# DLRM top tower: embedding lookup, pairwise dot products, three dense layers

A Trainium2 kernel in raw Bass, and a series of changes to it. Each change is traced through the code, then its result is given.

The kernel runs 2048 samples as eight units of 256. For 12 tables the vector engine builds one-hot matrices and the tensor engine multiplies them with table rows held in SBUF as a high and a low part; the other 20 tables are gathered by Pool and transposed on the tensor engine. The scalar and vector engines collect both kinds of result from the two banks of `vecs_ps` into `vecs`, `gram` forms all pairwise dot products in `prods_ps`, and three dense layers follow. At start-up the ids are transposed into `idt_ps`, a view of `prods_ps`, then copied to `ids_t`, stored to `ids_scratch` and broadcast into `ids_wide`, while W1 is staged in `w1_stage`, which shares its bytes with `rows[1]` and part of `prods`. Each engine has its own instruction stream, and only counted semaphores order the streams against each other.

## The inputs

The reference program's inputs, by name, type and shape:

~~~text
dense_ctx: float32 [2048, 16]
ids: int32 [2048, 32]
tbl_0: float32 [1250, 64]
tbl_1: float32 [1250, 64]
tbl_2: float32 [1250, 64]
tbl_3: float32 [12500, 64]
tbl_4: float32 [125000, 64]
tbl_5: float32 [1250, 64]
tbl_6: float32 [125000, 64]
tbl_7: float32 [1000, 64]
tbl_8: float32 [1000, 64]
tbl_9: float32 [1000, 64]
tbl_10: float32 [125000, 64]
tbl_11: float32 [1000, 64]
tbl_12: float32 [1000, 64]
tbl_13: float32 [1250, 64]
tbl_14: float32 [1250, 64]
tbl_15: float32 [1000, 64]
tbl_16: float32 [1250, 64]
tbl_17: float32 [1000, 64]
tbl_18: float32 [1000, 64]
tbl_19: float32 [12500, 64]
tbl_20: float32 [1000, 64]
tbl_21: float32 [1250, 64]
tbl_22: float32 [1000, 64]
tbl_23: float32 [1250, 64]
tbl_24: float32 [1000, 64]
tbl_25: float32 [1000, 64]
tbl_26: float32 [12500, 64]
tbl_27: float32 [1000, 64]
tbl_28: float32 [1000, 64]
tbl_29: float32 [1250, 64]
tbl_30: float32 [1250, 64]
tbl_31: float32 [1250, 64]
W_top1: float32 [512, 512]
b_top1: float32 [512]
W_top2: float32 [512, 256]
b_top2: float32 [256]
W_top3: float32 [256, 1]
~~~

## The kernel

This version passes the check below.

~~~python
from contextlib import ExitStack
import concourse.bass as bass
from concourse import mybir
F32 = mybir.dt.float32
F32R = mybir.dt.float32r
F16 = mybir.dt.float16
I32 = mybir.dt.int32
ALU = mybir.AluOpType
ACT = mybir.ActivationFunctionType
BATCH, FIELDS, DIM, CTX = 2048, 32, 64, 16
P = 128
UNIT = 2 * P
UNITS = BATCH // UNIT
SELECTED = [7, 8, 9, 11, 12, 15, 17, 18, 20, 22, 24, 25]
GATHERED = [f for f in range(FIELDS) if f not in SELECTED]
N_SEL, N_GAT = len(SELECTED), len(GATHERED)
KROWS = 125
PARTS = 2
RING = 4
SEL_BANK = 2
STAGES = N_SEL // SEL_BANK
GAT_BANK = 4
Q = 4
CH = FIELDS // Q
ROUNDS = 2
PER_ROUND = 32 // ROUNDS
H1, H2 = 512, 256
J1, J2 = H1 // P, H2 // P
def grouped(fields, size):
    return [fields[i:i + size] for i in range(0, len(fields), size)]
def runs(fields):
    out, i = [], 0
    while i < len(fields):
        k = i + 1
        step = fields[k] - fields[i] if k < len(fields) else 1
        while k < len(fields) and fields[k] - fields[k - 1] == step:
            k += 1
        out.append((i, fields[i], step, k - i))
        i = k
    return out
SEL_GROUPS, GAT_GROUPS = grouped(SELECTED, SEL_BANK), grouped(GATHERED, GAT_BANK)
NS = len(SEL_GROUPS)
NG = len(GAT_GROUPS) + 1
GROUPS = NS + NG
AHEAD = RING // SEL_BANK
assert GROUPS % 2 == 0 or UNITS % 2 == 0
def pair_row(n, m):
    return n * (2 * FIELDS - 1 - n) // 2 + m - n - 1
W1_LOADS = 1 + sum(((n + 1) % CH > 0) + (-(-(n + 1) // CH) < Q) for n in range(FIELDS - 1))
def bank_of(b, g):
    return (b * GROUPS + g) % 2
def dlrm_tower_kernel(nc, dense_ctx, ids, tables, w1, b1, w2, b2, w3, out):
    chunks = [tables[f].shape[0] // KROWS for f in SELECTED]
    first_chunk = [sum(chunks[:i]) for i in range(N_SEL)]
    most = max(chunks)
    stage_chunks = [(first_chunk[SEL_BANK * g], sum(chunks[SEL_BANK * g:SEL_BANK * (g + 1)])) for g in range(STAGES)]
    with ExitStack() as ctx:
        def sb(name, shape, dt):
            return ctx.enter_context(nc.sbuf_tensor(name, shape, dt))
        def psum(name, shape, dt):
            return ctx.enter_context(nc.psum_tensor(name, shape, dt))
        def sem(name):
            return ctx.enter_context(nc.semaphore(name))
        ident = sb("ident", [P, P], F32)
        row_ids = {c: sb(f"row_ids{c}", [P, c], F32) for c in sorted(set(chunks))}
        ids_sel = sb("ids_sel", [P, BATCH // P, N_SEL], F32)
        ids_t = sb("ids_t", [N_SEL, BATCH], F16)
        ids_unit = [sb(f"ids_unit{b}", [P, 2, FIELDS], I32) for b in range(2)]
        ctx_unit = [sb(f"ctx_unit{b}", [P, 2, 32], F32) for b in range(2)]
        ids_wide = [sb(f"ids_wide{b}", [P, N_SEL, UNIT], F16) for b in range(2)]
        tabs = sb("tabs", [KROWS, sum(chunks), PARTS, DIM], F32R)
        onehot = [sb(f"onehot{r}", [KROWS, most, UNIT], F32R) for r in range(RING)]
        rows0 = sb("rows0", [P, N_GAT, 2, DIM], F32)
        rows1_prods = sb("rows1_prods", [P, N_GAT * 2 * DIM + CH * UNIT], F32)
        rows = [rows0[:], rows1_prods[:, 0:N_GAT * 2 * DIM].rearrange("p (k h d) -> p k h d", k=N_GAT, h=2)]
        prods = rows1_prods[:, N_GAT * 2 * DIM:].rearrange("p (c s) -> p c s", c=CH)
        moved = [sb(f"moved{b}", [P, SEL_BANK, P], F32) for b in range(2)]
        vecs = sb("vecs", [P, P, FIELDS], F32)
        prods_hi = sb("prods_hi", [P, CH, UNIT], F32R)
        prods_lo = sb("prods_lo", [P, CH, UNIT], F32R)
        w1_hi = sb("w1_hi", [P, CH, H1], F32R)
        w1_lo = sb("w1_lo", [P, CH, H1], F32R)
        w2_sb = sb("w2_sb", [P, J1, H2], F32)
        w3_sb = sb("w3_sb", [P, J2], F32)
        b1_sb = sb("b1_sb", [P, J1], F32)
        b2_sb = sb("b2_sb", [P, J2], F32)
        h1 = sb("h1", [P, J1, UNIT], F32)
        h2_ids = sb("h2_ids", [P, 4 * UNIT], F32)
        h2 = h2_ids[:, 0:J2 * UNIT].rearrange("p (j s) -> p j s", j=J2)
        ids_all = h2_ids[:, J2 * UNIT:].bitcast(I32).rearrange("p (t f) -> p t f", f=FIELDS)
        y = [sb(f"y{b}", [1, UNIT], F32) for b in range(2)]
        w1_stage = rows1_prods[:, 0:CH * H1].rearrange("p (c j) -> p c j", c=CH)
        stage = [h1[0:KROWS].rearrange("p j s -> p (j s)").rearrange("p (k d) -> p k d", d=DIM),
                 h2_ids[0:KROWS].rearrange("p (k d) -> p k d", d=DIM)]
        assert max(k for _, k in stage_chunks) * DIM <= J1 * UNIT
        vecs_ps = psum("vecs_ps", [P, 2, 512], F32)
        prods_ps = psum("prods_ps", [P, ROUNDS, 2, PER_ROUND, FIELDS], F32)
        h1_ps = psum("h1_ps", [P, J1, UNIT], F32)
        h2_ps = prods_ps[:, 0, 0, :, :].rearrange("p i m -> p (i m)").rearrange("p (j s) -> p j s", j=J2)
        y_ps = prods_ps[0:1, 0, 1, 0:UNIT // FIELDS, :].rearrange("p i m -> p (i m)")
        idt_ps = prods_ps[0:N_SEL].rearrange("p r h i m -> p (r h i m)")
        def sel_bank(bank):
            return vecs_ps[:, bank, :].rearrange("p (k h s) -> p k h s", k=SEL_BANK, h=2)
        def gat_bank(bank):
            return vecs_ps[:, bank, :].rearrange("p (k s) -> p k s", k=GAT_BANK)
        def of_round(t, r):
            return t.rearrange("p c (x i) -> p c x i", i=32)[:, :, :, PER_ROUND * r:PER_ROUND * (r + 1)]
        ids_scratch = nc.dram_tensor("ids_scratch", (N_SEL, BATCH), F16, kind="Internal").ap()
        ids_all_in = sem("ids_all_in")
        ids_in = [sem(f"ids_in{b}") for b in range(2)]
        ctx_in = [sem(f"ctx_in{b}") for b in range(2)]
        wide_in = [sem(f"wide_in{b}") for b in range(2)]
        stage_in = [sem(f"stage_in{b}") for b in range(2)]
        scratch_out = sem("scratch_out")
        w1_in = sem("w1_in")
        w_in = sem("w_in")
        rows_in = [sem(f"rows_in{b}") for b in range(2)]
        y_out = [sem(f"y_out{b}") for b in range(2)]
        ident_zero = sem("ident_zero")
        ident_ready = sem("ident_ready")
        row_ids_ready = sem("row_ids_ready")
        w1_zero = sem("w1_zero")
        ctx_zero = sem("ctx_zero")
        ids_float = sem("ids_float")
        ids_turned = sem("ids_turned")
        ids_t_ready = sem("ids_t_ready")
        tabs_hi_ready = sem("tabs_hi_ready")
        tabs_ready = sem("tabs_ready")
        w1_hi_ready = sem("w1_hi_ready")
        w1_ready = sem("w1_ready")
        onehot_ready = sem("onehot_ready")
        first_used = sem("first_used")
        group_full = sem("group_full")
        moved_ready = sem("moved_ready")
        sel_emptied = sem("sel_emptied")
        gat_emptied = sem("gat_emptied")
        gram_full = sem("gram_full")
        prods_step = sem("prods_step")
        hi_ready = sem("hi_ready")
        lo_ready = sem("lo_ready")
        h1_full = sem("h1_full")
        h1_ready = sem("h1_ready")
        h2_full = sem("h2_full")
        h2_ready = sem("h2_ready")
        y_full = sem("y_full")
        y_free = sem("y_free")
        y_ready = sem("y_ready")
        passed = {e: sem(f"passed_{e}") for e in ("pe", "pool", "sp")}
        block = ctx.enter_context(nc.Block())
        @block.sync
        def _(sp):
            def load_unit(n, b):
                sp.dma_start(ids_unit[b][:], ids[bass.ds(n * UNIT, UNIT), :].rearrange("(h p) f -> p h f", p=P))\
                  .then_inc(ids_in[b], 16)
                sp.dma_start(ctx_unit[b][:, :, 0:CTX],
                             dense_ctx[bass.ds(n * UNIT, UNIT), :].rearrange("(h p) f -> p h f", p=P))\
                  .then_inc(ctx_in[b], 16)
            def load_wide(n, b):
                sp.dma_start(ids_wide[b][:], ids_scratch[:, bass.ds(n * UNIT, UNIT)].partition_broadcast(P))\
                  .then_inc(wide_in[b], 16)
            def load_w1(n):
                q = (n + 1) // CH
                m = n + 1
                if m % CH:
                    sp.dma_start(w1_stage[32 * q + n:32 * q + n + 1, m - CH * q:CH, :],
                                 w1[pair_row(n, m):pair_row(n, m) + CH * (q + 1) - m, :]
                                 .rearrange("(a k) j -> a k j", a=1)).then_inc(w1_in, 16)
                    q += 1
                if q < Q:
                    m = CH * q
                    sp.dma_start(w1_stage[32 * q + n:P:32, :, :],
                                 w1[pair_row(n, m):pair_row(n, m) + CH * (Q - q), :]
                                 .rearrange("(q k) j -> q k j", k=CH)).then_inc(w1_in, 16)
            sp.sem_inc(y_free, 2)
            sp.dma_start(ids_all, ids.rearrange("(t p) f -> p t f", p=P)).then_inc(ids_all_in, 16)
            sp.wait_ge(ctx_zero, 2)
            load_unit(0, 0)
            sp.wait_ge(w1_zero, 1)
            sp.dma_start(w1_stage[0:CTX, 0, :], w1[FIELDS * (FIELDS - 1) // 2:, :]).then_inc(w1_in, 16)
            for n in range(8):
                load_w1(n)
            sp.wait_ge(ids_t_ready, 1)
            sp.dma_start(ids_scratch, ids_t[:]).then_inc(scratch_out, 16)
            for n in range(8, 12):
                load_w1(n)
            sp.wait_ge(scratch_out, 16)
            load_wide(0, 0)
            for n in range(12, FIELDS - 1):
                load_w1(n)
            load_wide(1, 1)
            load_unit(1, 1)
            sp.dma_start(b1_sb[:], b1.rearrange("(c p) -> p c", p=P), allow_slow_non_contiguous=True)\
              .then_inc(w_in, 16)
            sp.dma_start(b2_sb[:], b2.rearrange("(c p) -> p c", p=P), allow_slow_non_contiguous=True)\
              .then_inc(w_in, 16)
            sp.dma_start(w3_sb[:], w3.rearrange("(c p) a -> p (c a)", p=P), allow_slow_non_contiguous=True)\
              .then_inc(w_in, 16)
            sp.dma_start(w2_sb[:], w2.rearrange("(c p) j -> p c j", p=P)).then_inc(w_in, 16)
            def load_next(n, i, b):
                sp.wait_ge(rows_in[b], 16 * 2 * N_GAT * (i + 1))
                sp.sem_inc(passed["sp"], 1)
                sp.wait_ge(group_full, GROUPS * (n + 2))
                sp.sem_inc(passed["sp"], 1)
                load_unit(n + 2, b)
                sp.wait_ge(onehot_ready, N_SEL * (n + 1))
                sp.sem_inc(passed["sp"], 1)
                load_wide(n + 2, b)
            def store(n, i, b):
                sp.wait_ge(y_ready, n + 2)
                sp.sem_inc(passed["sp"], 1)
                sp.dma_start(out[bass.ds(n * UNIT, UNIT), :].rearrange("s a -> a s"), y[b][:]).then_inc(y_out[b], 16)
                sp.wait_ge(y_out[b], 16 * (i + 1))
                sp.sem_inc(y_free, 1)
            load_next(0, 0, 0)
            with sp.Fori(0, UNITS // 2 - 2) as i:
                load_next(2 * i + 1, i, 1)
                store(2 * i, i, 0)
                load_next(2 * i + 2, i + 1, 0)
                store(2 * i + 1, i, 1)
            load_next(UNITS - 3, UNITS // 2 - 2, 1)
            for n in range(UNITS - 4, UNITS):
                store(n, n // 2, n % 2)
        @block.gpsimd
        def _(pool):
            nc.gpsimd.memset(w1_stage, 0.0).then_inc(w1_zero, 1)
            nc.gpsimd.memset(ident[:], 0.0).then_inc(ident_zero, 1)
            pool.wait_ge(ident_zero, 1)
            nc.gpsimd.affine_select(out=ident[:], in_=ident[:], compare_op=ALU.not_equal, fill=1.0, base=0,
                                    pattern=[[-1, P]], channel_multiplier=1).then_inc(ident_ready, 1)
            for c, t in row_ids.items():
                nc.gpsimd.iota(t[:], pattern=[[1, c]], base=0, channel_multiplier=c,
                               allow_small_or_imprecise_dtypes=True).then_inc(row_ids_ready, 1)
            def gather(i, b):
                pool.wait_ge(ids_in[b], 16 * (i + 1))
                pool.wait_ge(gat_emptied, NG * (2 * i + b + 1))
                pool.sem_inc(passed["pool"], 1)
                for k, f in enumerate(GATHERED):
                    for h in range(2):
                        nc.gpsimd.indirect_dma_start(
                            out=rows[b][:, k, h, :], out_offset=None, in_=tables[f],
                            in_offset=bass.IndirectOffsetOnAxis(ap=ids_unit[b][:, h, f:f + 1], axis=0))\
                          .then_inc(rows_in[b], 16)
            gather(0, 0)
            pool.wait_ge(w1_ready, 1)
            gather(0, 1)
            with pool.Fori(1, UNITS // 2) as i:
                for b in range(2):
                    gather(i, b)
        @block.scalar
        def _(act):
            act.sem_inc(gat_emptied, 2 * NG)
            act.sem_inc(y_ready, 1)
            def gathered(n, b):
                for g, fields in enumerate(GAT_GROUPS):
                    act.wait_ge(group_full, GROUPS * (n + 1) + NS + g + 1)
                    bank = gat_bank(bank_of(b, NS + g))
                    for at, f, step_, count in runs(fields):
                        last = nc.scalar.copy(
                            vecs[:, :, f:f + step_ * (count - 1) + 1:step_].rearrange("p s f -> p f s"),
                            bank[:, at:at + count, :])
                    last.then_inc(gat_emptied, 1)
            def move(n, g, b):
                act.wait_ge(group_full, GROUPS * (n + 1) + g + 1)
                bank = bank_of(b, g)
                nc.scalar.copy(moved[bank][0:DIM], sel_bank(bank)[DIM:P, :, 0, :])
                nc.scalar.copy(moved[bank][DIM:P], sel_bank(bank)[0:DIM, :, 1, :]).then_inc(moved_ready, 1)
            def products(n, r, s):
                if s == 0:
                    act.wait_ge(gram_full, ROUNDS * n + r + 1)
                for q in range(Q):
                    c0 = 1 if q == 0 else 0
                    nc.scalar.copy(
                        of_round(prods[32 * q:32 * q + 32, c0:CH, :], r)
                        .rearrange("p c (h s) i -> p h s i c", h=2)[:, :, s],
                        prods_ps[32 * s:32 * s + 32, r, :, :, CH * q + c0:CH * q + CH])\
                      .then_inc(prods_step, 1)
            def high(n):
                act.wait_ge(prods_step, ROUNDS * Q * Q * (n + 1))
                nc.scalar.copy(prods_hi[:], prods).then_inc(hi_ready, 1)
            def layer1(n, half):
                act.wait_ge(h1_full, 2 * n + half + 1)
                for j in range(2 * half, 2 * half + 2):
                    nc.scalar.activation(h1[:, j, :], h1_ps[:, j, :], ACT.Relu, bias=b1_sb[:, j:j + 1])\
                      .then_inc(h1_ready, 1)
            def layers23(n, b):
                act.wait_ge(h2_full, n + 1)
                for j in range(J2):
                    nc.scalar.activation(h2[:, j, :], h2_ps[:, j, :], ACT.Relu, bias=b2_sb[:, j:j + 1])\
                      .then_inc(h2_ready, 1)
                act.wait_ge(y_full, n + 1)
                act.wait_ge(y_free, n + 1)
                nc.scalar.copy(y[b][:], y_ps).then_inc(y_ready, 1)
            def vectors(n, b):
                gathered(n, b)
                act.wait_ge(group_full, GROUPS * (n + 2))
                act.wait_ge(lo_ready, n + 1)
                bank = bank_of(b, GROUPS - 1)
                nc.scalar.copy(prods[0:32, 0, :], vecs_ps[0:32, bank, 0:UNIT]).then_inc(gat_emptied, 1)
            def step(n, b, before):
                vectors(n, b)
                for g in range(2):
                    move(n + 1, g, 1 - b)
                for r in range(ROUNDS):
                    for s in range(Q):
                        products(n, r, s)
                if before:
                    layer1(n - 1, 0)
                for g in range(2, NS - 2):
                    move(n + 1, g, 1 - b)
                if before:
                    layer1(n - 1, 1)
                high(n)
                for g in range(NS - 2, NS):
                    move(n + 1, g, 1 - b)
                if before:
                    layers23(n - 1, 1 - b)
            def load_stage(g):
                for k in range(SEL_BANK * g, SEL_BANK * (g + 1)):
                    at = first_chunk[k] - stage_chunks[g][0]
                    act.dma_start(stage[g % 2][:, at:at + chunks[k], :],
                                  tables[SELECTED[k]].rearrange("(p c) d -> p c d", c=chunks[k]))\
                       .then_inc(stage_in[g % 2], 16)
            def high_tables(g):
                act.wait_ge(stage_in[g % 2], 16 * SEL_BANK * (g // 2 + 1))
                c0, k = stage_chunks[g]
                nc.scalar.copy(tabs[:, c0:c0 + k, 0, :], stage[g % 2][:, 0:k, :]).then_inc(tabs_hi_ready, 1)
            load_stage(0)
            act.wait_ge(ids_float, 1)
            load_stage(1)
            for g in range(STAGES):
                high_tables(g)
                if g >= 1 and g + 1 < STAGES:
                    act.wait_ge(tabs_ready, g)
                    load_stage(g + 1)
                if g >= STAGES // 2:
                    move(0, g - STAGES // 2, 0)
            for g in range(STAGES - STAGES // 2, STAGES // 2 + 1):
                move(0, g, 0)
            act.wait_ge(w1_in, 16 * W1_LOADS)
            nc.scalar.copy(w1_hi[:], w1_stage).then_inc(w1_hi_ready, 1)
            act.wait_ge(w_in, 16 * 4)
            for g in range(STAGES // 2 + 1, NS):
                move(0, g, 0)
            step(0, 0, False)
            with act.Fori(0, UNITS // 2 - 1) as i:
                step(2 * i + 1, 1, True)
                step(2 * i + 2, 0, True)
            for half in range(2):
                layer1(UNITS - 2, half)
            layers23(UNITS - 2, 0)
            vectors(UNITS - 1, 1)
            for r in range(ROUNDS):
                for s in range(Q):
                    products(UNITS - 1, r, s)
            high(UNITS - 1)
            for half in range(2):
                layer1(UNITS - 1, half)
            layers23(UNITS - 1, 1)
        @block.vector
        def _(dve):
            dve.sem_inc(lo_ready, 1)
            for b in range(2):
                nc.vector.memset(ctx_unit[b][:], 0.0).then_inc(ctx_zero, 1)
            dve.wait_ge(ids_all_in, 16)
            for at, f, step_, count in runs(SELECTED):
                last = nc.vector.tensor_copy(ids_sel[:, :, at:at + count],
                                             ids_all[:, :, f:f + step_ * (count - 1) + 1:step_])
            last.then_inc(ids_float, 1)
            def low_tables(g):
                c0, k = stage_chunks[g]
                dve.wait_ge(tabs_hi_ready, g + 1)
                nc.vector.tensor_tensor(tabs[:, c0:c0 + k, 1, :], stage[g % 2][:, 0:k, :],
                                        tabs[:, c0:c0 + k, 0, :].bitcast(F32), ALU.subtract).then_inc(tabs_ready, 1)
            def one_hot(n, k, b):
                before = k - RING if k >= RING else N_SEL - 1 - (N_SEL - 1 - k) % RING
                units, g = (n + 1 if k >= RING else n), before // SEL_BANK
                if before % SEL_BANK == 0:
                    dve.wait_ge(first_used, NS * units + g + 1)
                else:
                    dve.wait_ge(group_full, GROUPS * units + g + 1)
                for c in range(chunks[k]):
                    last = nc.vector.tensor_scalar(onehot[k % RING][:, c, :], ids_wide[b][0:KROWS, k, :],
                                                   row_ids[chunks[k]][0:KROWS, c:c + 1], None, ALU.is_equal)
                last.then_inc(onehot_ready, 1)
            def one_hots(n, ks, b):
                for k in ks:
                    one_hot(n, k, b)
            def add(n, g, b):
                dve.wait_ge(moved_ready, NS * n + g + 1)
                bank = bank_of(b, g)
                (_, f, step_, count), = runs(SEL_GROUPS[g])
                for h in range(2):
                    half = slice(DIM * h, DIM * h + DIM)
                    last = nc.vector.tensor_tensor(
                        vecs[half, :, f:f + step_ * (count - 1) + 1:step_].rearrange("p s f -> p f s"),
                        sel_bank(bank)[half, :, h, :], moved[bank][half], ALU.add)
                last.then_inc(sel_emptied, 1)
            def low(n):
                dve.wait_ge(hi_ready, n + 1)
                nc.vector.tensor_tensor(prods_lo[:], prods, prods_hi[:].bitcast(F32), ALU.subtract)\
                  .then_inc(lo_ready, 1)
            def pair(n, g, b):
                one_hots(n, range(SEL_BANK * g, SEL_BANK * (g + 1)), b)
            def step(n, i1, b):
                dve.wait_ge(wide_in[1 - b], 16 * (i1 + 1))
                for g in range(AHEAD):
                    pair(n + 1, g, 1 - b)
                for g in range(2):
                    pair(n + 1, g + AHEAD, 1 - b)
                dve.wait_ge(gram_full, ROUNDS * (n + 1))
                for g in range(2):
                    add(n + 1, g, 1 - b)
                for g in range(2, NS - AHEAD):
                    pair(n + 1, g + AHEAD, 1 - b)
                    add(n + 1, g, 1 - b)
                low(n)
                for g in range(NS - AHEAD, NS):
                    add(n + 1, g, 1 - b)
            dve.wait_ge(ids_turned, 1)
            nc.vector.tensor_copy(ids_t[:], idt_ps).then_inc(ids_t_ready, 1)
            for g in range(2):
                low_tables(g)
            dve.wait_ge(row_ids_ready, len(row_ids))
            dve.wait_ge(wide_in[0], 16)
            for g in range(NS):
                pair(0, g, 0)
                if g + 2 < STAGES:
                    low_tables(g + 2)
                if g >= AHEAD:
                    add(0, g - AHEAD, 0)
            dve.wait_ge(w1_hi_ready, 1)
            nc.vector.tensor_tensor(w1_lo[:], w1_stage, w1_hi[:].bitcast(F32), ALU.subtract).then_inc(w1_ready, 1)
            for g in range(NS - AHEAD, NS):
                add(0, g, 0)
            step(0, 0, 0)
            with dve.Fori(0, UNITS // 2 - 1) as i:
                step(2 * i + 1, i + 1, 1)
                step(2 * i + 2, i + 1, 0)
            low(UNITS - 1)
        @block.tensor
        def _(pe):
            pe.sem_inc(first_used, NS)
            pe.sem_inc(group_full, GROUPS)
            def select(n, groups, b):
                for _ in select_steps(n, groups, b):
                    pass
            def select_steps(n, groups, b):
                for g in groups:
                    if g < 2:
                        pe.wait_ge(gat_emptied, NG * (n + 2) - 1 + g)
                    else:
                        pe.wait_ge(sel_emptied, NS * n + g - 1)
                    for at in range(SEL_BANK):
                        k = SEL_BANK * g + at
                        pe.wait_ge(onehot_ready, N_SEL * n + k + 1)
                        for c in range(chunks[k]):
                            last = nc.tensor.matmul(
                                vecs_ps[:, bank_of(b, g), UNIT * at:UNIT * (at + 1)],
                                tabs[:, first_chunk[k] + c, :, :].rearrange("p a d -> p (a d)"),
                                onehot[k % RING][:, c, :], start=(c == 0), stop=(c == chunks[k] - 1),
                                skip_group_check=True)
                            if c == chunks[k] - 1:
                                last.then_inc(first_used if at < SEL_BANK - 1 else group_full, 1)
                            yield
            def turn(n, i, b):
                pe.wait_ge(rows_in[b], 16 * 2 * N_GAT * (i + 1))
                for x in range(NG):
                    if x < 2:
                        pe.wait_ge(sel_emptied, NS * (n + 1) - 1 + x)
                    else:
                        pe.wait_ge(gat_emptied, NG * (n + 2) + x - 1)
                    bank = bank_of(b, NS + x)
                    if x == NG - 1:
                        pe.wait_ge(ctx_in[b], 16 * (i + 1))
                        for h in range(2):
                            last = nc.tensor.transpose(gat_bank(bank)[0:32, h, :], ctx_unit[b][:, h, :], ident[:])
                    else:
                        for at in range(len(GAT_GROUPS[x])):
                            last = nc.tensor.transpose(
                                gat_bank(bank)[:, at, :],
                                rows[b][:, GAT_BANK * x + at, :, :].rearrange("p h d -> p (h d)"), ident[:])
                    last.then_inc(group_full, 1)
            def gram(n, r, outs=0, between=(), each=0):
                between = iter(between)
                if r == 0:
                    pe.wait_ge(gat_emptied, NG * (n + 3))
                    pe.wait_ge(sel_emptied, NS * (n + 1))
                    if not isinstance(n, int) or n > 0:
                        pe.wait_ge(y_ready, outs)
                    pe.sem_inc(passed["pe"], 1)
                for i in range(PER_ROUND):
                    for h in range(2):
                        for s in range(Q):
                            v = vecs[DIM * h:DIM * h + DIM, 32 * s + PER_ROUND * r + i, :]
                            last = nc.tensor.matmul(prods_ps[32 * s:32 * s + 32, r, h, i, :], v, v, start=True, stop=True,
                                                    skip_group_check=True)
                    if i == PER_ROUND - 1:
                        last.then_inc(gram_full, 1)
                    for _ in range(each):
                        next(between, None)
                for _ in between:
                    pass
            def layer1(n, half):
                for _ in layer1_steps(n, half):
                    pass
            def layer1_steps(n, half):
                if half == 0:
                    pe.wait_ge(lo_ready, n + 2)
                for j in range(2 * half, 2 * half + 2):
                    block_j = slice(P * j, P * j + P)
                    for c in range(CH):
                        terms = ((w1_hi, prods_hi), (w1_hi, prods_lo), (w1_lo, prods_hi))
                        for t, (w, z) in enumerate(terms):
                            last = nc.tensor.matmul(h1_ps[:, j, :], w[:, c, block_j], z[:, c, :],
                                                    start=(c == 0 and t == 0),
                                                    stop=(c == CH - 1 and t == len(terms) - 1))
                            if j == 2 * half + 1 and c == CH - 1 and t == len(terms) - 1:
                                last.then_inc(h1_full, 1)
                            yield
            def layers23(n, grams):
                pe.wait_ge(prods_step, Q * Q * (ROUNDS * grams - 1))
                for j in range(J1):
                    pe.wait_ge(h1_ready, J1 * n + j + 1)
                    for o in range(J2):
                        last = nc.tensor.matmul(h2_ps[:, o, :], w2_sb[:, j, P * o:P * o + P], h1[:, j, :],
                                                start=(j == 0 and o == 0), stop=(j == J1 - 1), skip_group_check=True)
                last.then_inc(h2_full, 1)
                for o in range(J2):
                    pe.wait_ge(h2_ready, J2 * n + o + 1)
                    last = nc.tensor.matmul(y_ps, w3_sb[:, o:o + 1], h2[:, o, :], start=(o == 0), stop=(o == J2 - 1))
                last.then_inc(y_full, 1)
            pe.wait_ge(ident_ready, 1)
            pe.wait_ge(ids_float, 1)
            for t in range(BATCH // P):
                last = nc.tensor.transpose(idt_ps[:, P * t:P * t + P], ids_sel[:, t, :], ident[:])
            last.then_inc(ids_turned, 1)
            for g in range(NS):
                pe.wait_ge(tabs_ready, g + 1)
                select(0, [g], 0)
            pe.wait_ge(ids_t_ready, 1)
            pe.wait_ge(w1_ready, 1)
            pe.wait_ge(w_in, 16 * 4)
            def step(n, i, b, before):
                turn(n, i, b)
                gram(n, 0, n, select_steps(n + 1, range(2), 1 - b), 2)
                gram(n, 1, n, layer1_steps(n - 1, 0) if before else (), 3)
                select(n + 1, range(2, NS - 2), 1 - b)
                if before:
                    layer1(n - 1, 1)
                select(n + 1, range(NS - 2, NS), 1 - b)
                if before:
                    layers23(n - 1, n + 1)
            step(0, 0, 0, False)
            with pe.Fori(0, UNITS // 2 - 1) as i:
                step(2 * i + 1, i, 1, True)
                step(2 * i + 2, i + 1, 0, True)
            for half in range(2):
                layer1(UNITS - 2, half)
            layers23(UNITS - 2, UNITS - 1)
            turn(UNITS - 1, UNITS // 2 - 1, 1)
            for r in range(ROUNDS):
                gram(UNITS - 1, r, UNITS)
            for half in range(2):
                layer1(UNITS - 1, half)
            layers23(UNITS - 1, UNITS)
_INS = ["dense_ctx", "ids"] + [f"tbl_{f}" for f in range(FIELDS)] + ["W_top1", "b_top1", "W_top2", "b_top2", "W_top3"]
def kernel(**inputs):
    import numpy as _np
    import concourse.bacc as _bacc
    from concourse import mybir as _mybir
    from concourse.bass_utils import run_bass_kernel_spmd as _run
    nc = _bacc.Bacc("TRN2", target_bir_lowering=False, num_devices=1)
    arrays, args = {}, {}
    for name in _INS:
        a = _np.ascontiguousarray(inputs[name])
        arrays[f"in_{name}_dram"] = a
        args[name] = nc.dram_tensor(f"in_{name}_dram", a.shape, _mybir.dt.from_np(a.dtype), kind="ExternalInput").ap()
    out = nc.dram_tensor("out_0_dram", (BATCH, 1), _mybir.dt.float32, kind="ExternalOutput").ap()
    dlrm_tower_kernel(nc, args["dense_ctx"], args["ids"], [args[f"tbl_{f}"] for f in range(FIELDS)], args["W_top1"],
                      args["b_top1"], args["W_top2"], args["b_top2"], args["W_top3"], out)
    r = _run(nc, [arrays], core_ids=[0])
    return r.results[0]["out_0_dram"]
~~~

## The check

Each version is built for the chip and then run in the instruction-level simulator with its race detector on. The run must end, and the outputs must be finite and agree with the reference within bounds. A version can fail by a data race (a PSUM bank conflict among them), a semaphore race, a deadlock, NaN or inf, wrong values, a read of memory that it has not written, or a refusal by the build. The simulator fills memory that was never written with NaN and refuses most reads of bytes that still belong to an earlier tile.

## Change 1, to the kernel above

~~~diff
--- before.py
+++ after.py
@@ -177,16 +177,9 @@
             load_unit(0, 0)
             sp.wait_ge(w1_zero, 1)
             sp.dma_start(w1_stage[0:CTX, 0, :], w1[FIELDS * (FIELDS - 1) // 2:, :]).then_inc(w1_in, 16)
-            for n in range(8):
-                load_w1(n)
-            sp.wait_ge(ids_t_ready, 1)
-            sp.dma_start(ids_scratch, ids_t[:]).then_inc(scratch_out, 16)
-            for n in range(8, 12):
+            for n in range(FIELDS - 1):
                 load_w1(n)
             sp.wait_ge(scratch_out, 16)
-            load_wide(0, 0)
-            for n in range(12, FIELDS - 1):
-                load_w1(n)
             load_wide(1, 1)
             load_unit(1, 1)
             sp.dma_start(b1_sb[:], b1.rearrange("(c p) -> p c", p=P), allow_slow_non_contiguous=True)\
@@ -327,19 +320,25 @@
             load_stage(0)
             act.wait_ge(ids_float, 1)
             load_stage(1)
+            act.wait_ge(ids_turned, 1)
+            nc.scalar.copy(ids_t[:, BATCH // 2:], idt_ps[:, BATCH // 2:]).then_inc(ids_t_ready, 1)
+            act.wait_ge(ids_t_ready, 2)
+            act.dma_start(ids_scratch, ids_t[:]).then_inc(scratch_out, 16)
             for g in range(STAGES):
                 high_tables(g)
+                if g == 0:
+                    act.wait_ge(scratch_out, 16)
+                    act.dma_start(ids_wide[0][:], ids_scratch[:, 0:UNIT].partition_broadcast(P))\
+                       .then_inc(wide_in[0], 16)
                 if g >= 1 and g + 1 < STAGES:
                     act.wait_ge(tabs_ready, g)
                     load_stage(g + 1)
                 if g >= STAGES // 2:
                     move(0, g - STAGES // 2, 0)
-            for g in range(STAGES - STAGES // 2, STAGES // 2 + 1):
-                move(0, g, 0)
             act.wait_ge(w1_in, 16 * W1_LOADS)
             nc.scalar.copy(w1_hi[:], w1_stage).then_inc(w1_hi_ready, 1)
             act.wait_ge(w_in, 16 * 4)
-            for g in range(STAGES // 2 + 1, NS):
+            for g in range(STAGES - STAGES // 2, NS):
                 move(0, g, 0)
             step(0, 0, False)
             with act.Fori(0, UNITS // 2 - 1) as i:
@@ -417,7 +416,7 @@
                 for g in range(NS - AHEAD, NS):
                     add(n + 1, g, 1 - b)
             dve.wait_ge(ids_turned, 1)
-            nc.vector.tensor_copy(ids_t[:], idt_ps).then_inc(ids_t_ready, 1)
+            nc.vector.tensor_copy(ids_t[:, 0:BATCH // 2], idt_ps[:, 0:BATCH // 2]).then_inc(ids_t_ready, 1)
             for g in range(2):
                 low_tables(g)
             dve.wait_ge(row_ids_ready, len(row_ids))
@@ -537,7 +536,7 @@
             for g in range(NS):
                 pe.wait_ge(tabs_ready, g + 1)
                 select(0, [g], 0)
-            pe.wait_ge(ids_t_ready, 1)
+            pe.wait_ge(ids_t_ready, 2)
             pe.wait_ge(w1_ready, 1)
             pe.wait_ge(w_in, 16 * 4)
             def step(n, i, b, before):
~~~

The ids_t evacuation is split between scalar and vector engines, the ids_scratch store and first ids_wide load move to the scalar queue, and move(0, 3) now follows the w1_hi copy. Two things are to be checked: whether both halves of ids_t are written before the store reads them, and whether the scalar engine's reordered waits form no cycle with SP, add and select.

The vector copy writes columns 0 to 1023 of `ids_t`, the scalar copy columns 1024 to 2047. Each follows `ids_turned` and adds 1 to `ids_t_ready`; no other line does. `act.wait_ge(ids_t_ready, 2)` therefore stands for both copies ahead of the store, and the tensor engine's wait for 2 keeps `gram` off both reads. Each half is two 512-column banks, so the two readers never share a bank, as the Trainium skill's page "PSUM — Partial Sum Buffer" demands. Both first loads from `ids_scratch` follow `scratch_out` 16.

The scalar engine issues moves 0 to 2 in the stage loop and 3 to 5 after `w1_hi`, each once. `move(0, 2)` needs `select` of group 2, hence `add(0, 0)`, which follows `low_tables(4)`; its `high_tables(4)` is issued earlier. SP's W1 loads need no scalar work, and its `w_in` loads add only the wait on `scratch_out`. `add(0, 3)` awaits `move(0, 3)`, which needs `sel_emptied` 2 from the earlier `add(0, 1)`. Moves 4 and 5 need `add(0, 2)` and `add(0, 3)`. Every wait points backwards, so no cycle forms.

Verdict: it passes the check.

Result: the version passed the check.

## Change 2, on top of change 1

~~~diff
--- before.py
+++ after.py
@@ -427,8 +427,10 @@
                     low_tables(g + 2)
                 if g >= AHEAD:
                     add(0, g - AHEAD, 0)
-            dve.wait_ge(w1_hi_ready, 1)
-            nc.vector.tensor_tensor(w1_lo[:], w1_stage, w1_hi[:].bitcast(F32), ALU.subtract).then_inc(w1_ready, 1)
+                if g == NS - 2:
+                    dve.wait_ge(w1_hi_ready, 1)
+                    nc.vector.tensor_tensor(w1_lo[:], w1_stage, w1_hi[:].bitcast(F32), ALU.subtract)\
+                      .then_inc(w1_ready, 1)
             for g in range(NS - AHEAD, NS):
                 add(0, g, 0)
             step(0, 0, 0)
~~~

The vector engine's wait on w1_hi_ready and its w1_lo subtraction move from after the first unit's one-hot loop to inside it, at g == NS - 2. Two things are to be checked: whether the scalar engine can reach the w1_hi copy without work the vector engine issues after that wait, and whether w1_ready still keeps gather(0, 1) off w1_stage until both readers finish.

At g = 4 the vector engine issues `pair(0, 4)` and `add(0, 2)` and then waits for `w1_hi_ready`. Ahead of the `w1_hi` copy the scalar engine has `high_tables` 0 to 5, moves 0 to 2 and the wait on `w1_in`. `load_stage(5)` needs `tabs_ready` 4, from `low_tables(3)` at g = 1. `move(0, 2)` needs `group_full` 15, and that selection needs `pair(0, 2)` and `add(0, 0)`, both at g = 2. SP fills `w1_in` after `ctx_zero` and `w1_zero` alone. Everything required lies before the new wait. What comes after it, `pair(0, 5)` and `add(0, 3)` onwards, feeds only `move(0, 5)` and later work, which the scalar engine issues after the copy.

`w1_stage` covers columns 0 to 4095 of `rows1_prods`, and `rows[1]` columns 0 to 2559, so `gather(0, 1)` overwrites W1. Pool issues it behind `pool.wait_ge(w1_ready, 1)`. The only increment is on the `w1_lo` subtraction, which itself waited for the `w1_hi` copy. A count of 1 therefore means that both readers have finished.

Verdict: it passes the check.

Result: the version passed the check.

## Change 3, on top of change 2

~~~diff
--- before.py
+++ after.py
@@ -177,9 +177,16 @@
             load_unit(0, 0)
             sp.wait_ge(w1_zero, 1)
             sp.dma_start(w1_stage[0:CTX, 0, :], w1[FIELDS * (FIELDS - 1) // 2:, :]).then_inc(w1_in, 16)
-            for n in range(FIELDS - 1):
+            for n in range(8):
+                load_w1(n)
+            sp.wait_ge(ids_t_ready, 1)
+            sp.dma_start(ids_scratch, ids_t[:]).then_inc(scratch_out, 16)
+            for n in range(8, 12):
                 load_w1(n)
             sp.wait_ge(scratch_out, 16)
+            load_wide(0, 0)
+            for n in range(12, FIELDS - 1):
+                load_w1(n)
             load_wide(1, 1)
             load_unit(1, 1)
             sp.dma_start(b1_sb[:], b1.rearrange("(c p) -> p c", p=P), allow_slow_non_contiguous=True)\
~~~

SP again waits for ids_t_ready, stores ids_t to ids_scratch and loads ids_wide[0] between its W1 loads, while the scalar queue keeps its own copies of both transfers. Two things are to be checked: whether SP's wait for a count of 1 covers both engines' writes to ids_t, and whether each awaited value of scratch_out and wide_in[0] still identifies the transfers its waiter needs.

Two lines on two engines raise `ids_t_ready` by 1: the vector copy of columns 0 to 1023 and the scalar copy of columns 1024 to 2047. Both follow `ids_turned`, and no line puts one before the other. `sp.wait_ge(ids_t_ready, 1)` can be met by either copy, and the half it does not stand for is unordered against `sp.dma_start(ids_scratch, ids_t[:])`, which reads all 2048 columns. That is a semaphore race at SP's wait, and on a chip the store could carry 1024 unwritten columns.

`scratch_out` now receives 16 from each of two stores, while SP and the scalar engine each wait for 16. The Trainium skill's page "DMA: Bandwidth & Descriptors" says that two transfers sharing a semaphore can fill a count between them, so 16 names neither store. `wide_in[0]` gets 32 from two loads of unit 0, so the vector engine's wait for 32 no longer stands for unit 2. These further faults come second: SP reaches them behind its wait for 1, the scalar engine behind its wait for 2, both on `ids_t_ready`.

Verdict: it fails with a semaphore race.

Result: the version failed with a semaphore race.

~~~text
SemaphoreRace: SP (I-75) waits for semaphore $123 ids_t_ready >= 1, which can be met by DVE (I-1247) (incremented it to 1) and also by Activation (I-786) (incremented it to 2): on hardware the wait may pass after either.
~~~
